# A change to a kernel

A Trainium2 kernel in Tile for eight cores. Each change is traced through the code before it is run; then its result is given, and at the end why.

## The inputs

From the reference program:

~~~python
kernel_name = 'mk_adaln_ffn_d2_seqx_r8_5d6784'
~~~

The reference program's inputs, by name, type and shape, before any split over the cores:

~~~text
x: bfloat16 [128, 32, 512]
cond_128: bfloat16 [128, 128]
fside_S_0: bfloat16 [32]
L0_cond_W0: bfloat16 [128, 128]
L0_cond_b0: bfloat16 [128]
L0_cond_W1: bfloat16 [128, 128]
L0_cond_b1: bfloat16 [128]
L0_cond_W2: bfloat16 [128, 8]
L0_cond_b2: bfloat16 [8]
L0_cond_weight: bfloat16 [8, 32, 32, 1]
L0_cond_bias_k: bfloat16 [8, 32]
L0_ffn_W_up: bfloat16 [512, 512]
L0_ffn_gate_w: bfloat16 [4, 512]
L0_ffn_expert_bias: bfloat16 [4]
L0_ffn_lora_A: bfloat16 [4, 8, 512]
L0_ffn_lora_B: bfloat16 [4, 512, 8]
L1_cond_weight: bfloat16 [32, 8, 9]
L1_cond_c_weight: bfloat16 [32, 128]
L1_ffn_W_base: bfloat16 [512, 512]
L1_ffn_b_base: bfloat16 [512]
L1_ffn_W_gate: bfloat16 [8, 512]
L1_ffn_A: bfloat16 [8, 16, 512]
L1_ffn_B: bfloat16 [8, 512, 16]
~~~

## The kernel

This version passes the check below.

~~~python
import ml_dtypes
import numpy as np
import concourse.libnrt as libnrt
from concourse import mybir
BF = mybir.dt.bfloat16
F32 = mybir.dt.float32
ALU = mybir.AluOpType
ACTF = mybir.ActivationFunctionType
AX = mybir.AxisListType
PE, DVE, ACT, POOL, SP = (
    mybir.EngineType.PE,
    mybir.EngineType.DVE,
    mybir.EngineType.Activation,
    mybir.EngineType.Pool,
    mybir.EngineType.SP,
)
BANKS = [0, 1, 2, 3, 4, 5, 6, 7, 2, 1, 3, 4, 5, 6, 7, 4, 3, 5, 6, 1, 7, 3, 4, 6, 5, 7, 1, 3, 2, 4, 6, 7, 3, 1, 2, 6, 4, 5, 7, 2, 1, 3, 4, 6, 5, 7, 1, 2, 3, 1, 2, 7, 4, 6, 3, 5, 1, 2, 1, 5, 2, 7, 4]
CONVS = (1, 2, 1)
CONV_OF = (0, 1, 1, 3)
CONV_LEN = (1, 2, 2, 1)
VIA_X = ()
VIA_O = ()
PIECES = [(0, 0, (0, 64)), (0, 0, (64, 128)), (0, 1, (0, 128)), (1, 0, (0, 128)), (1, 1, (0, 128)), (2, 0, (0, 128)), (2, 1, (0, 128)), (3, 0, (0, 128)), (3, 1, (0, 64)), (3, 1, (64, 128))]
ORDER = """
spin512 spin512 spin512 spin256 spin256 spin256 spin256 spin128 uT condT condTc uTc0:D rsW spin256 spin256
h1mm uTc1:A GU0 h1 W1f GU1 spin256 spin256 spin256 spin128 h2mm spin128 xT1 W2f h2 lgmm xTc1:A xT0 nm th
xTc0:D spin256 spin128 XWa1 den bkz wk4_0:A rec wk4_1:P XWa0 ex rs sT att XWb0 attlo wk4_2:P w36c:D wk4_3:D
attT sTc:A rs36 XG0 attTc XWc0:D xT2 rs36c:A XGc0:A aggmm0 rsWc xTc2:D lT aggmm1 agg0 lTc:A aggbmm GL XG1 agg1
ccwT XWb1 aggb ccwTc GS XGc1:A Z0 aggc2 XWc1:A xT3 aggc0 zs0 zmb Z1 xTc3:A zx0 XWa2 zm0 wd zs1 zT0 zx1 XG2
ctxmm M0 zTc0:D zm1 aggc3 ctxc D0 cwT XGc2:A aggc1 zT1 Z2 x1_0 XWb2 zs2 x1b0:P C0_0 zTc1:D XWc2:A zx2 C0_1 zm2
C0_2 C0_3 zT2 XG3 M1 y2_0_0:A y2_0_3:D y2_0_2:A D1 y2_0_1:D zTc2:A M2 XGc3:D y1_0_0 D2 x1_1 XWa3 Z3 y1_0_1
x1b1:P hg0_0 x1_2 hg0_1 XWb3 m8_0 zs3 C1_0 nb0 x1b2:P mk0 XWc3:A zx3 C1_1 zm3 u0 C1_2 rt0 zT3 C1_3 hw0 zTc3:A
hwT0 M3 y2_1_1:A y2_1_0:D D3 y2_1_2:A y2_1_3:D Ba0 hTc0:A y1_1_0 y2_2_3:A y2_2_0:A Bb0 x1_3 y2_2_1:A y2_2_2:A
OD0 y1_1_1 hg1_0 o0_0 hg1_1 C3_0 m8_1 mk1 Ba1 nb1 o0_1 u1 Bb1 rt1 hw1 y1_2_0 hwT1 C3_1 C3_2 hTc1:D hg2_0
y1_2_1 OD1 hg2_1 o1_0 C3_3 m8_2 nb2 mk2 o1_1 u2 rt2 hw2 Ba2 y2_3_0:A y2_3_1:D y2_3_2:A y2_3_3:D hwT2 Bb2
hTc2:A y1_3_0 OD2 y1_3_1 hg3_0 o2_0 spin256 hg3_1 Ba3 m8_3 mk3 Bb3 nb3 o2_1 u3 rt3 hw3 x1b3:D spin256 spin256
spin256 spin128 hwT3 hTc3:D spin256 spin256 spin128 OD3 o3_0 o3_1
"""
def input_shard_spec():
    batch = ("core_a", "core_b", "hbm")
    return {
        "x": (batch, None, None),
        "cond_128": (batch, None),
        "L0_ffn_W_up": (batch, None),
        "L0_ffn_lora_B": (None, batch, None),
        "L1_ffn_W_base": (batch, None),
        "L1_ffn_W_gate": (batch, None),
        "L1_ffn_A": (batch, None, None),
        "L1_ffn_B": (None, batch, None),
    }
def _constants():
    p = np.arange(128)
    ident = np.eye(128)
    gm = (p[:, None] % 32) // 8 == np.arange(4)[None, :]
    return np.concatenate([ident, gm], axis=1).astype(ml_dtypes.bfloat16)
def kernel(tc, ins, outs):
    nc = tc.nc
    out = outs[0]
    groups = [list(range(8))]
    def D(name):
        h = ins[name]
        return h[tuple(slice(None) for _ in h.shape)]
    table = nc.inline_tensor(_constants(), name="own_consts")
    with tc.sbuf_pool(name="w", bufs=1) as wp, tc.sbuf_pool(name="a", bufs=1) as ap, tc.psum_pool(
        name="ps", bufs=1
    ) as pp:
        osb = [wp.tile([128, 512], BF, name=f"osb{t}") for t in range(4)]
        recv = [wp.tile([128, 8, 256], BF, name=f"recv{n}") for n in range(len(PIECES))]
        cut = [(t, slice(*rows), slice(256 * c, 256 * c + 256)) for t, c, rows in PIECES]
        gathered = [wp.tile([128, 8, n], BF, name=f"gathered{k}") for k, n in enumerate((128, 128, 128, 328))]
        with tc.collective(
            replica_groups=groups, shared_outs=[r[:] for r in recv + gathered], sems=len(cut) + len(gathered)
        ) as cc:
            with tc.manual_schedule(engines={PE, ACT, DVE, POOL}):
                body(tc, nc, D, table, wp, ap, pp, osb, cc, gathered, cc.sems[len(cut) :])
            rows_of = out[:, :, :].rearrange("(r t i) c h -> t (i c) r h", r=8, t=4, i=4)
            for arm in tc.SwitchCoreId([POOL, SP], n=128):
                phys = int(arm)
                rank = arm.logical % 8
                root = libnrt.logical_to_physical_core_id(arm.logical - rank, 0)
                assert root // 8 == phys // 8
                if rank == 0:
                    total = 0
                    for r in range(1, 8):
                        src = libnrt.logical_to_physical_core_id(arm.logical + r, 0)
                        total += bin(libnrt.get_dma_mask_from_physical(src, phys)).count("1")
                    cc.wait_entry_barrier(synchronizes=[])
                    stored = set()
                    for n, (t, p, s) in enumerate(cut):
                        if t not in stored:
                            stored.add(t)
                            for c in (slice(0, 256), slice(256, 512)) if t == 0 else (slice(0, 512),):
                                nc.sync.dma_start(rows_of[t][:, 0, c], osb[t][:, c])
                        cc.wait_inc(cc.sems[n], total, acquire=[recv[n][p]])
                        nc.sync.dma_start(rows_of[t][p, 1:8, s], recv[n][p, 1:8, :])
                else:
                    mask = libnrt.get_dma_mask_from_physical(phys, root)
                    for n, (t, p, s) in enumerate(cut):
                        cc.remote_dma(
                            recv[n][p, rank, :],
                            osb[t][p, s],
                            remote_sem=cc.sems[n],
                            pid=root % 8,
                            routing_id=arm.pa.rid,
                            dma_engine_mask=mask,
                        )
def body(tc, nc, D, table, wp, ap, pp, osb, cc, gathered, gsems):
    te, ve, se, gp = nc.tensor, nc.vector, nc.scalar, nc.gpsimd
    def W(shape, dt, name):
        return wp.tile(shape, dt, name=name)
    banks = iter(BANKS)
    def bank(shape, dt=F32):
        n = next(banks)
        return pp.tile(shape, dt, name=f"bank{n}", offset=2048 * n)
    def tmp(shape, dt, name, bufs=2):
        return ap.tile(shape, dt, name=name, tag=name, bufs=bufs)
    cst = W([128, 132], BF, "cst")
    cond = W([128, 128], BF, "cond")
    W0, W1 = W([128, 128], BF, "W0"), W([128, 128], BF, "W1")
    W2 = W([128, 8], BF, "W2")
    b0, b1 = W([128, 1], BF, "b0"), W([128, 1], BF, "b1")
    b2 = W([128, 8], BF, "b2")
    wk = W([16, 32, 32], BF, "wk")
    bk = W([16, 32], BF, "bk")
    bkz = W([16, 640], BF, "bkz")
    x = [W([128, 2, 512], BF, f"x{h}") for h in range(2)]
    rows_u = W([128, 512], BF, "rows_u")
    rows_s = W([128, 512], BF, "rows_s")
    rows_l = W([128, 128], BF, "rows_l")
    eb = W([128, 36], BF, "eb")
    cw = W([128, 72], BF, "cw")
    ccw = W([128, 128], BF, "ccw")
    fs = W([128, 1], BF, "fs")
    bb = W([128, 512], BF, "bb")
    ones = W([128, 128], BF, "ones")
    ones = W([128, 128], BF, "ones")
    ve.memset(cond[:], 0.0)
    ve.memset(ones[:], 1.0)
    ve.memset(rows_u[64:128, :], 0.0)
    ve.memset(b2[:], 0.0)
    ve.memset(eb[:], 0.0)
    ve.memset(rows_l[:], 0.0)
    ve.memset(rows_s[64:128, :], 0.0)
    ve.memset(ccw[:], 0.0)
    ve.memset(bkz[:], 0.0)
    xv = D("x").rearrange("(t i) c h -> (i c) t h", t=4)
    wkv = D("L0_cond_weight").rearrange("k o i u -> k o (i u)").unsqueeze(0).to_broadcast([2, 8, 32, 32])
    sp = nc.sync
    sp.dma_start(cst[:], table[:, :])
    sp.dma_start(rows_u[0:64, :], D("L0_ffn_W_up"))
    sp.dma_start(cond[0:16, :], D("cond_128"))
    sp.dma_start(W0[:], D("L0_cond_W0"))
    sp.dma_start(W1[:], D("L0_cond_W1"))
    sp.dma_start(x[0][:], xv[:, 0:2, :])
    sp.dma_start(W2[:], D("L0_cond_W2"))
    sp.dma_start(wk[:], wkv)
    sp.dma_start(rows_s[81:113, :], D("L0_ffn_lora_A").rearrange("e r h -> (e r) h"))
    sp.dma_start(rows_s[113:117, :], D("L0_ffn_gate_w"))
    sp.dma_start(rows_s[0:64, :], D("L1_ffn_W_base"))
    sp.dma_start(rows_s[64:80, :], D("L1_ffn_A").rearrange("e r h -> (e r) h"))
    sp.dma_start(rows_s[80:81, :], D("L1_ffn_W_gate"))
    sp.dma_start(x[1][:], xv[:, 2:4, :])
    sp.dma_start(
        rows_l[0:64, 0:32].rearrange("p (e r) -> p e r", e=4), D("L0_ffn_lora_B").rearrange("e o r -> o e r")
    )
    sp.dma_start(rows_l[64:128, :].rearrange("p (e r) -> p e r", e=8), D("L1_ffn_B").rearrange("e o r -> o e r"))
    sp.dma_start(cw[:], D("L1_cond_weight").rearrange("o c k -> o (c k)").unsqueeze(0).to_broadcast([4, 32, 72]))
    sp.dma_start(ccw[0:32, :], D("L1_cond_c_weight"))
    sp.dma_start(bb[:], D("L1_ffn_b_base").unsqueeze(0).to_broadcast([128, 512]))
    gp.dma_start(b0[:], D("L0_cond_b0").unsqueeze(1))
    gp.dma_start(b1[:], D("L0_cond_b1").unsqueeze(1))
    gp.dma_start(b2[0:1, :], D("L0_cond_b2").unsqueeze(0))
    gp.dma_start(bk[:], D("L0_cond_bias_k").unsqueeze(0).to_broadcast([2, 8, 32]))
    gp.dma_start(eb[0:1, 32:36], D("L0_ffn_expert_bias").unsqueeze(0))
    gp.dma_start(fs[:], D("fside_S_0").unsqueeze(0).unsqueeze(2).to_broadcast([4, 32, 1]))
    ident = cst[:, 0:128]
    id16 = cst[0:16, 0:16]
    gm = cst[:, 128:132]
    half = W([128, 128], BF, "half")
    ve.memset(half[:], 0.5)
    h2 = W([128, 128], F32, "h2")
    ve.memset(h2[:], 0.0)
    att = W([128, 128], BF, "att")
    ve.memset(att[:], 0.0)
    attT = W([128, 16], BF, "attT")
    warm = W([1, 1], F32, "warm")
    se.activation(warm[:], ones[0:1, 0:1], ACTF.Gelu)
    agg32 = W([128, 4, 128], F32, "agg32")
    agg = W([128, 4, 128], BF, "agg")
    ve.memset(agg32[:], 0.0)
    x1p = []
    for n in CONVS:
        p = W([128, n, 640], BF, f"x1p{len(x1p)}")
        ve.memset(p[:, :, 0:4], 0.0)
        ve.memset(p[:, :, 516:520], 0.0)
        x1p += [(p[:, q, 4:516], p) for q in range(n)]
    wk4 = W([16, 32, 4, 32], BF, "wk4")
    W1f, W2f = W([128, 128], F32, "W1f"), W([128, 8], F32, "W2f")
    zm = [W([128, 128], BF, f"zm{t}") for t in range(4)]
    for t in range(4):
        ve.memset(zm[t][:], 0.0)
    xT = [W([128, 4, 128], BF, f"xT{t}") for t in range(4)]
    w36T = W([128, 4, 36], BF, "w36T")
    send_u = [W([128, 128], BF, f"send_u{h}") for h in range(2)]
    send_l, send_s = W([128, 128], BF, "send_l"), W([128, 328], BF, "send_s")
    all_u, all_l, all_s = gathered[0:2], gathered[2], gathered[3]
    ve.memset(send_s[:].rearrange("p (c o) -> p c o", c=4)[:, :, 81:82], 0.0)
    XW = [W([128, 512], BF, f"XW{t}") for t in range(4)]
    XG = [W([128, 36], F32, f"XG{t}") for t in range(4)]
    x1b = [W([128, 512], BF, f"x1b{t}") for t in range(4)]
    condT = W([128, 16], BF, "condT")
    h1 = W([128, 16], F32, "h1")
    nm, sm, rs = W([128, 1], F32, "nm"), W([128, 1], F32, "sm"), W([128, 1], F32, "rs")
    th, den, ex = W([128, 8], F32, "th0"), W([128, 8], F32, "den"), W([128, 8], F32, "ex")
    aggb = W([128, 4], F32, "aggb")
    rs36 = W([128, 36], F32, "rs36")
    rsw = W([128, 1], F32, "rsw")
    ccwT = W([128, 4, 32], BF, "ccwT")
    ctx = W([128, 16], F32, "ctx")
    wd = W([128, 9, 4, 8], BF, "wd")
    cwT = W([128, 9, 32], BF, "cwT")
    quarter = [slice(32 * i, 32 * i + 32) for i in range(4)]
    busy = bank([128, 512])
    P = {}
    steps = {}
    def step(*names):
        def add(f):
            for n in names:
                steps[n] = f
            return f
        return add
    def spin(cols):
        te.matmul(
            busy[:, 0:cols],
            ones[:],
            ones[:].unsqueeze(1).to_broadcast([128, cols // 128, 128]),
            start=True,
            stop=True,
        )
    def cp(eng, dst, src):
        (se.copy if eng == "A" else gp.tensor_copy if eng == "P" else ve.tensor_copy)(dst, src)
    @step("condT")
    def _():
        P["condT"] = bank([128, 16], BF)
        te.transpose(P["condT"][:], cond[:], cst[:, 0:16])
    @step("condTc")
    def _():
        ve.tensor_copy(condT[:], P["condT"][:])
    @step("h1mm")
    def _():
        P["h1"] = bank([128, 16])
        te.matmul(P["h1"][:], W0[:], condT[:], start=True, stop=True)
    @step("h1")
    def _():
        se.activation(h1[:], P["h1"][:], ACTF.Gelu, bias=b0[:])
    @step("W1f")
    def _():
        ve.tensor_copy(W1f[:], W1[:])
    @step("h2mm")
    def _():
        P["h2"] = bank([128, 16])
        te.matmul(P["h2"][:], W1f[:], h1[:], start=True, stop=True)
    @step("h2")
    def _():
        se.activation(h2[:, 0:16], P["h2"][:], ACTF.Gelu, bias=b1[:])
    @step("W2f")
    def _():
        se.mul(W2f[:], W2[:], 0.5)
    @step("lgmm")
    def _():
        P["lg"] = bank([128, 8])
        te.matmul(P["lg"][:], half[:], b2[:], start=True, stop=False)
        te.matmul(P["lg"][:], h2[:], W2f[:], start=False, stop=True)
    @step("nm")
    def _():
        ve.tensor_reduce(nm[:], P["lg"][:], op=ALU.max, axis=AX.X, negate=True)
    @step("th")
    def _():
        se.activation(th[:], P["lg"][:], ACTF.Tanh, bias=nm[:])
    @step("den")
    def _():
        ve.tensor_scalar(den[:], th[:], -1.0, 1.0, ALU.mult, ALU.add)
    @step("rec")
    def _():
        ve.reciprocal(den[:], den[:])
    @step("ex")
    def _():
        ve.scalar_tensor_tensor(ex[:], th[:], 1.0, den[:], ALU.add, ALU.mult, accum_out=sm[:])
    @step("rs")
    def _():
        ve.reciprocal(rs[:], sm[:])
    @step("att")
    def _():
        ve.tensor_scalar(att[:, 0:8], ex[:], rs[:], None, ALU.mult)
    @step("attlo")
    def _():
        ve.scalar_tensor_tensor(att[:, 8:16], ex[:], rs[:], att[:, 0:8], ALU.mult, ALU.subtract)
    @step("attT")
    def _():
        P["att"] = bank([128, 16], BF)
        te.transpose(P["att"][:], att[:], cst[:, 0:16])
    @step("attTc")
    def _():
        ve.tensor_copy(attT[:], P["att"][:])
    @step("wk4_0", "wk4_1", "wk4_2", "wk4_3")
    def _(n, e):
        o = slice(8 * int(n[-1]), 8 * int(n[-1]) + 8)
        cp(e, wk4[:, o], wk[:, o].unsqueeze(2).to_broadcast([16, 8, 4, 32]))
    @step("bkz")
    def _():
        gp.tensor_copy(
            bkz[:].rearrange("p (i q) -> p i q", q=160)[:, :, 0:32], bk[:].unsqueeze(1).to_broadcast([16, 4, 32])
        )
    @step("aggmm0", "aggmm1")
    def _(n):
        h = int(n[-1])
        P["pw", h] = bank([128, 16, 16])
        for o in range(16):
            te.matmul(
                P["pw", h][:, o, :], wk4[:, 16 * h + o].rearrange("p i c -> p (i c)"), attT[0:16, :], start=True, stop=True
            )
    @step("aggbmm")
    def _():
        P["pb"] = bank([128, 4])
        for i in range(4):
            te.matmul(
                P["pb"][:],
                bkz[:, 128 * i : 128 * i + 128],
                attT[0:16, :].rearrange("p (t i) -> p i t", i=4)[:, i],
                start=i == 0,
                stop=i == 3,
            )
    @step("agg0", "agg1")
    def _(n):
        h = int(n[-1])
        for i, g in enumerate(quarter):
            cp(
                "DA"[h],
                agg32[g, :, 32 * i + 16 * h : 32 * i + 16 * h + 16],
                P["pw", h][g].rearrange("p o (t i) -> p i t o", i=4)[:, i],
            )
    @step("aggb")
    def _():
        ve.tensor_copy(aggb[:], P["pb"][:])
    @step("aggc0", "aggc1", "aggc2", "aggc3")
    def _(n):
        t = int(n[-1])
        gp.tensor_copy(agg[:, t, :], agg32[:, t, :])
    @step("zmb")
    def _():
        for t in range(4):
            gp.tensor_copy(zm[t][:, 32:33], aggb[:, t : t + 1])
    @step("rs36")
    def _():
        P["pr"] = bank([128, 36])
        for hc in range(4):
            te.matmul(P["pr"][:], ones[:], w36T[:, hc, :], start=hc == 0, stop=hc == 3)
    @step("rs36c")
    def _(n, e):
        cp(e, rs36[:], P["pr"][:])
    @step("xT0", "xT1", "xT2", "xT3")
    def _(n):
        t = int(n[-1])
        P[n] = bank([128, 4, 128], BF)
        for hc in range(4):
            te.transpose(P[n][:, hc, :], x[t // 2][:, t % 2, hc * 128 : hc * 128 + 128], ident)
    @step("xTc0", "xTc1", "xTc2", "xTc3")
    def _(n, e):
        t = int(n[-1])
        cp(e, xT[t][:], P[f"xT{t}"][:])
    @step("uT")
    def _():
        P["u"] = bank([128, 4, 64], BF)
        for hc in range(4):
            te.transpose(P["u"][:, hc, :], rows_u[:, hc * 128 : hc * 128 + 128], cst[:, 0:64])
    @step("uTc0", "uTc1")
    def _(n, e):
        h = int(n[-1])
        cp(e, send_u[h][:].rearrange("p (c o) -> p c o", c=2), P["u"][:, 2 * h : 2 * h + 2, :])
    @step("w36c")
    def _(n, e):
        cp(e, w36T[:], P["s"][:, :, 81:117])
    def gather(k, dst, src):
        inc = cc.remote_dma_broadcast_einops(dst[:], src[:], remote_sem=gsems[k], repeat="R p f -> S p R f")
        cc.wait_inc(gsems[k], inc, acquire=[dst[:]])
    @step("GU0", "GU1")
    def _(n):
        h = int(n[-1])
        gather(h, all_u[h], send_u[h])
    @step("rsW")
    def _():
        ve.tensor_reduce(rsw[0:64, :], rows_u[0:64, :], op=ALU.add, axis=AX.X)
    @step("rsWc")
    def _():
        gp.tensor_copy(rows_l[0:64, 32:33], rsw[0:64, :])
    @step("lT")
    def _():
        P["l"] = bank([128, 128], BF)
        te.transpose(P["l"][:], rows_l[:], ident)
    @step("lTc")
    def _(n, e):
        cp(e, send_l[:], P["l"][:])
    @step("GL")
    def _():
        gather(2, all_l, send_l)
    @step("sT")
    def _():
        P["s"] = bank([128, 4, 128], BF)
        for hc in range(4):
            te.transpose(P["s"][:, hc, 0:117], rows_s[:, hc * 128 : hc * 128 + 128], cst[:, 0:117])
    @step("sTc")
    def _(n, e):
        cp(e, send_s[:].rearrange("p (c o) -> p c o", c=4)[:, :, 0:81], P["s"][:, :, 0:81])
    @step("GS")
    def _():
        gather(3, all_s, send_s)
    @step("ccwT")
    def _():
        P["ccw"] = bank([128, 32], BF)
        te.transpose(P["ccw"][:], ccw[:], cst[:, 0:32])
    @step("ccwTc")
    def _():
        ve.tensor_copy(ccwT[:], P["ccw"][:].unsqueeze(1).to_broadcast([128, 4, 32]))
    @step("wd")
    def _():
        gp.tensor_tensor(
            wd[:],
            cw[:].rearrange("p (c k) -> p k c", k=9).unsqueeze(2).to_broadcast([128, 9, 4, 8]),
            gm.unsqueeze(1).unsqueeze(3).to_broadcast([128, 9, 4, 8]),
            ALU.mult,
        )
    @step("cwT")
    def _():
        ve.transpose(cwT[:].rearrange("p a b -> p (a b)"), wd[:].rearrange("p a b c -> p (a b c)"))
    @step("ctxmm")
    def _():
        P["ctx"] = bank([128, 16])
        te.matmul(P["ctx"][:], ccwT[:].rearrange("p j o -> p (j o)"), condT[:], start=True, stop=True)
    @step("ctxc")
    def _():
        se.activation(ctx[:], P["ctx"][:], ACTF.Identity, bias=fs[:])
    T4 = range(4)
    @step(*[f"XG{t}" for t in T4])
    def _(n):
        t = int(n[-1])
        P[n] = bank([128, 36])
        for hc in range(4):
            te.matmul(P[n][:], xT[t][:, hc, :], w36T[:, hc, :], start=hc == 0, stop=hc == 3)
    @step(*[f"XGc{t}" for t in T4])
    def _(n, e):
        t = int(n[-1])
        cp(e, XG[t][:], P[f"XG{t}"][:])
    @step(*[f"XWa{t}" for t in T4], *[f"XWb{t}" for t in T4])
    def _(n):
        t, h = int(n[-1]), "ab".index(n[2])
        if h == 0:
            P["XW", t] = bank([128, 512])
        for q in range(2):
            te.matmul(
                P["XW", t][:],
                xT[t][:, 2 * h + q, :],
                all_u[h][:, :, 64 * q : 64 * q + 64],
                start=h + q == 0,
                stop=h + q == 2,
            )
    @step(*[f"XWc{t}" for t in T4])
    def _(n, e):
        t = int(n[-1])
        cp(e, XW[t][:], P["XW", t][:])
    @step(*[f"Z{t}" for t in T4])
    def _(n):
        t = int(n[-1])
        P[n] = bank([128, 36])
        te.matmul(P[n][:], ones[:], eb[:], start=True, stop=False)
        te.matmul(P[n][:], agg32[:, t, :], XG[t][:], start=False, stop=True)
    @step(*[f"zs{t}" for t in T4])
    def _(n):
        t = int(n[-1])
        P[n] = tmp([128, 36], F32, "zs")
        ve.scalar_tensor_tensor(P[n][:], rs36[:], aggb[:, t : t + 1], P[f"Z{t}"][:], ALU.mult, ALU.add)
    @step(*[f"zx{t}" for t in T4])
    def _(n):
        t = int(n[-1])
        P[n] = tmp([128, 1], F32, "m")
        ve.tensor_reduce(P[n][:], P[f"zs{t}"][:, 32:36], op=ALU.max, axis=AX.X)
    @step(*[f"zm{t}" for t in T4])
    def _(n):
        t = int(n[-1])
        zs = P[f"zs{t}"]
        ve.scalar_tensor_tensor(
            zm[t][:, 0:32].rearrange("p (e r) -> p e r", r=8),
            zs[:, 32:36].unsqueeze(2).to_broadcast([128, 4, 8]),
            P[f"zx{t}"][:],
            zs[:, 0:32].rearrange("p (e r) -> p e r", r=8),
            ALU.is_ge,
            ALU.mult,
        )
    @step(*[f"zT{t}" for t in T4])
    def _(n):
        t = int(n[-1])
        P[n] = bank([128, 128], BF)
        te.transpose(P[n][:], zm[t][:], ident)
    @step(*[f"zTc{t}" for t in T4])
    def _(n, e):
        t = int(n[-1])
        P[n] = tmp([128, 128], BF, "zT")
        cp(e, P[n][:], P[f"zT{t}"][:])
    @step(*[f"M{t}" for t in T4])
    def _(n):
        t = int(n[-1])
        P[n] = bank([128, 512])
        te.matmul(P[n][:], agg[:, t, :], XW[t][:], start=True, stop=False)
        if t in VIA_X:
            te.matmul(P[n][:], ident, x[t // 2][:, t % 2, :], start=False, stop=False)
    @step(*[f"D{t}" for t in T4])
    def _(n):
        t = int(n[-1])
        te.matmul(P[f"M{t}"][:], P[f"zTc{t}"][:], all_l[:, :, 0:64], start=False, stop=True)
    @step(*[f"x1_{t}" for t in T4])
    def _(n):
        t = int(n[-1])
        if t in VIA_X:
            se.copy(x1p[t][0], P[f"M{t}"][:])
        else:
            ve.tensor_tensor(x1p[t][0], P[f"M{t}"][:], x[t // 2][:, t % 2, :], ALU.add)
    @step(*[f"x1b{t}" for t in T4])
    def _(n, e):
        t = int(n[-1])
        (gp if e == "P" else ve).tensor_tensor(x1b[t][:], x1p[t][0], bb[:], ALU.add)
    @step(*[f"C{t}_{s}" for t in T4 for s in range(4)])
    def _(n):
        t, s = int(n[1]), int(n[3])
        c, xp = CONV_LEN[t], x1p[t][1]
        if s == 0:
            P["C", t] = [bank([128, c, 128]) for i in range(4)]
        for k in ((0, 1, 2), (3, 4), (5, 6), (7, 8))[s]:
            for i, g in enumerate(quarter):
                for j in range(4):
                    te.matmul(
                        P["C", t][i][32 * j : 32 * j + 32, :, :],
                        cwT[g, k, :],
                        xp[g, :, 32 * j + k : 32 * j + k + 512].rearrange("p n (b r) -> p n b r", r=128)[:, :, :, 0:32],
                        start=k == 0,
                        stop=k == 8,
                        tile_position=(32 * i, 32 * j),
                    )
    @step(*[f"y2_{t}_{i}" for t in T4 for i in range(4)])
    def _(n, e):
        t, i = int(n[3]), int(n[5])
        f = CONV_OF[t]
        if ("y2", t) not in P:
            P["y2", t] = tmp([128, 4, 4, 32], BF, "y2")
        dst = P["y2", t][:, :, i, :]
        src = P["C", f][i][:, t - f, :].rearrange("p (b r) -> p b r", r=32)
        bias = ctx[:, 4 * t + i : 4 * t + i + 1]
        if e == "A":
            se.activation(dst, src, ACTF.Identity, bias=bias)
        else:
            ve.tensor_scalar(dst, src, bias, None, ALU.add)
    @step(*[f"y1_{t}_{h}" for t in T4 for h in range(2)])
    def _(n):
        t, h = int(n[3]), int(n[5])
        if h == 0:
            P[f"y1_{t}"] = tmp([128, 4, 128], BF, "y1", 4)
        b = slice(2 * h, 2 * h + 2)
        ve.transpose(
            P[f"y1_{t}"][:, b].rearrange("p b q -> p (b q)"), P["y2", t][:, b].rearrange("p b i r -> p (b i r)")
        )
    @step(*[f"hg{t}_{h}" for t in T4 for h in range(2)])
    def _(n):
        t, h = int(n[2]), int(n[4])
        if h == 0:
            P[f"hg{t}"] = bank([128, 8, 17])
        for j in (2 * h, 2 * h + 1):
            te.matmul(
                P[f"hg{t}"][:],
                P[f"y1_{t}"][:, j, :],
                all_s[:, :, 82 * j + 64 : 82 * j + 81],
                start=j == 0,
                stop=j == 3,
            )
    @step(*[f"m8_{t}" for t in T4])
    def _(n):
        t = int(n[-1])
        P[n] = tmp([128, 8], F32, "m8")
        ve.max(P[n][:], P[f"hg{t}"][:, :, 16])
    @step(*[f"mk{t}" for t in T4])
    def _(n):
        t = int(n[-1])
        P[n] = tmp([128, 8], F32, "mk")
        ve.tensor_scalar(P[n][:], P[f"hg{t}"][:, :, 16], P[f"m8_{t}"][:, 1:2], 0.5, ALU.is_ge, ALU.mult)
    @step(*[f"nb{t}" for t in T4])
    def _(n):
        t = int(n[-1])
        P[n] = tmp([128, 1], F32, "nb")
        m8 = P[f"m8_{t}"]
        ve.tensor_scalar(P[n][:], m8[:, 0:1], m8[:, 1:2], -0.5, ALU.add, ALU.mult)
    @step(*[f"u{t}" for t in T4])
    def _(n):
        t = int(n[-1])
        P[n] = tmp([128, 8], F32, "u")
        se.activation(P[n][:], P[f"hg{t}"][:, :, 16], ACTF.Tanh, bias=P[f"nb{t}"][:])
    @step(*[f"rt{t}" for t in T4])
    def _(n):
        t = int(n[-1])
        P[n] = tmp([128, 8], F32, "rt")
        ve.scalar_tensor_tensor(P[n][:], P[f"u{t}"][:], 1.0, P[f"mk{t}"][:], ALU.add, ALU.mult)
    @step(*[f"hw{t}" for t in T4])
    def _(n):
        t = int(n[-1])
        P[n] = tmp([128, 8, 16], BF, "hw")
        ve.tensor_tensor(
            P[n][:],
            P[f"hg{t}"][:, :, 0:16],
            P[f"rt{t}"][:].unsqueeze(2).to_broadcast([128, 8, 16]),
            ALU.mult,
        )
    @step(*[f"hwT{t}" for t in T4])
    def _(n):
        t = int(n[-1])
        P[n] = bank([128, 128], BF)
        te.transpose(P[n][:], P[f"hw{t}"][:].rearrange("p e r -> p (e r)"), ident)
    @step(*[f"hTc{t}" for t in T4])
    def _(n, e):
        t = int(n[-1])
        P[n] = tmp([128, 128], BF, "hT")
        cp(e, P[n][:], P[f"hwT{t}"][:])
    @step(*[f"Ba{t}" for t in T4], *[f"Bb{t}" for t in T4])
    def _(n):
        t, h = int(n[-1]), "ab".index(n[1])
        if h == 0:
            P["B", t] = bank([128, 512])
        for j in (2 * h, 2 * h + 1):
            te.matmul(
                P["B", t][:], P[f"y1_{t}"][:, j, :], all_s[:, :, 82 * j : 82 * j + 64], start=j == 0, stop=False
            )
        if h and t in VIA_O:
            te.matmul(P["B", t][:], ident, x1b[t][:], start=False, stop=False)
    @step(*[f"OD{t}" for t in T4])
    def _(n):
        t = int(n[-1])
        te.matmul(P["B", t][:], P[f"hTc{t}"][:], all_l[:, :, 64:128], start=False, stop=True)
    @step(*[f"o{t}_{c}" for t in T4 for c in range(2)])
    def _(n):
        t, c = int(n[1]), int(n[3])
        s = slice(256 * c, 256 * c + 256)
        if t in VIA_O:
            se.copy(osb[t][:, s], P["B", t][:, s])
        else:
            ve.tensor_tensor(osb[t][:, s], P["B", t][:, s], x1b[t][:, s], ALU.add)
    for name in ORDER.split():
        name, _, eng = name.partition(":")
        if name.startswith("spin"):
            spin(int(name[4:]))
        else:
            f = steps[name]
            f(*(name, eng)[: f.__code__.co_argcount])
~~~

## The check

Each version is built for the chip and then run in the instruction-level simulator with its race detector on. The run must end, and the outputs must be finite and agree with the reference within bounds. A version can fail by a data race, a semaphore race, a deadlock, NaN or inf, wrong values, a read of memory that it has not written, or a refusal by the build. The simulator fills memory that was never written with NaN and refuses most reads of bytes that still belong to an earlier tile. Tile gives a tile its slot at its first write; tiles of one tag take their slots in the order in which the code first writes them, while other ready work may be reordered; a deadlock over slots is found when the kernel is built. The race detector takes semaphore waits and drains, with what follows from them, as order. Queue order serves between TensorE's matmuls and transposes, except in the row-tile case below; on another engine it does not order a compute instruction's write after an earlier compute instruction's read, whatever the distance. It also counts as data races, when nothing orders them, two engines on one PSUM bank and 32-partition quadrant, reads included; two matmuls from different row tiles of one tiling mode into one bank and quadrant; and two Pool instructions in which different Q7 cores both read or both write the same 16 partitions, the cores being counted from each operand's start partition. A wait on an engine's compute instruction covers its earlier compute instructions. Most reads of SBUF or PSUM bytes last written under another tensor's name are refused, padding included.

## Change 1, to the kernel above

~~~diff
--- before.py
+++ after.py
@@ -14,27 +14,29 @@
     mybir.EngineType.Pool,
     mybir.EngineType.SP,
 )
-BANKS = [0, 1, 2, 3, 4, 5, 6, 7, 2, 1, 3, 4, 5, 6, 7, 4, 3, 5, 6, 1, 7, 3, 4, 6, 5, 7, 1, 3, 2, 4, 6, 7, 3, 1, 2, 6, 4, 5, 7, 2, 1, 3, 4, 6, 5, 7, 1, 2, 3, 1, 2, 7, 4, 6, 3, 5, 1, 2, 1, 5, 2, 7, 4]
+BANKS = [0, 1, 2, 3, 4, 5, 6, 7, 2, 3, 1, 4, 5, 6, 7, 4, 2, 5, 1, 6, 7, 2, 4, 1, 2, 5, 4, 7, 6, 1, 5, 4, 3, 1, 7, 6, 5, 2, 4, 3, 1, 7, 6, 2, 5, 3, 7, 1, 1, 3, 5, 2, 7, 4, 1, 6, 3, 4, 2, 7, 5, 2, 4]
 CONVS = (1, 2, 1)
 CONV_OF = (0, 1, 1, 3)
 CONV_LEN = (1, 2, 2, 1)
 VIA_X = ()
-VIA_O = ()
+VIA_O = (3,)
+SPLIT_Z = (1, 2, 3)
 PIECES = [(0, 0, (0, 64)), (0, 0, (64, 128)), (0, 1, (0, 128)), (1, 0, (0, 128)), (1, 1, (0, 128)), (2, 0, (0, 128)), (2, 1, (0, 128)), (3, 0, (0, 128)), (3, 1, (0, 64)), (3, 1, (64, 128))]
 ORDER = """
-spin512 spin512 spin512 spin256 spin256 spin256 spin256 spin128 uT condT condTc uTc0:D rsW spin256 spin256
-h1mm uTc1:A GU0 h1 W1f GU1 spin256 spin256 spin256 spin128 h2mm spin128 xT1 W2f h2 lgmm xTc1:A xT0 nm th
-xTc0:D spin256 spin128 XWa1 den bkz wk4_0:A rec wk4_1:P XWa0 ex rs sT att XWb0 attlo wk4_2:P w36c:D wk4_3:D
-attT sTc:A rs36 XG0 attTc XWc0:D xT2 rs36c:A XGc0:A aggmm0 rsWc xTc2:D lT aggmm1 agg0 lTc:A aggbmm GL XG1 agg1
-ccwT XWb1 aggb ccwTc GS XGc1:A Z0 aggc2 XWc1:A xT3 aggc0 zs0 zmb Z1 xTc3:A zx0 XWa2 zm0 wd zs1 zT0 zx1 XG2
-ctxmm M0 zTc0:D zm1 aggc3 ctxc D0 cwT XGc2:A aggc1 zT1 Z2 x1_0 XWb2 zs2 x1b0:P C0_0 zTc1:D XWc2:A zx2 C0_1 zm2
-C0_2 C0_3 zT2 XG3 M1 y2_0_0:A y2_0_3:D y2_0_2:A D1 y2_0_1:D zTc2:A M2 XGc3:D y1_0_0 D2 x1_1 XWa3 Z3 y1_0_1
-x1b1:P hg0_0 x1_2 hg0_1 XWb3 m8_0 zs3 C1_0 nb0 x1b2:P mk0 XWc3:A zx3 C1_1 zm3 u0 C1_2 rt0 zT3 C1_3 hw0 zTc3:A
-hwT0 M3 y2_1_1:A y2_1_0:D D3 y2_1_2:A y2_1_3:D Ba0 hTc0:A y1_1_0 y2_2_3:A y2_2_0:A Bb0 x1_3 y2_2_1:A y2_2_2:A
-OD0 y1_1_1 hg1_0 o0_0 hg1_1 C3_0 m8_1 mk1 Ba1 nb1 o0_1 u1 Bb1 rt1 hw1 y1_2_0 hwT1 C3_1 C3_2 hTc1:D hg2_0
-y1_2_1 OD1 hg2_1 o1_0 C3_3 m8_2 nb2 mk2 o1_1 u2 rt2 hw2 Ba2 y2_3_0:A y2_3_1:D y2_3_2:A y2_3_3:D hwT2 Bb2
-hTc2:A y1_3_0 OD2 y1_3_1 hg3_0 o2_0 spin256 hg3_1 Ba3 m8_3 mk3 Bb3 nb3 o2_1 u3 rt3 hw3 x1b3:D spin256 spin256
-spin256 spin128 hwT3 hTc3:D spin256 spin256 spin128 OD3 o3_0 o3_1
+spin512 spin512 spin512 spin256 spin256 spin256 spin256 spin128 uT condT uTc0:A condTc rsW spin256 spin256
+h1mm GU0 h1 uTc1:D W1f GU1 spin256 spin256 spin256 spin128 h2mm spin128 xT0 W2f h2 lgmm xTc0:A xT1 nm th
+xTc1:D spin256 spin128 XWa0 den bkz wk4_0:A rec wk4_1:P XWa1 ex rs sT att XWb0 attlo w36c:A wk4_3:D wk4_2:A
+attT attTc spin256 spin128 xT2 XWc0:D rsWc aggmm0 xTc2:A aggbmm aggmm1 agg0 sTc:A wd lT ccwT agg1 XG0 aggb XG2
+lTc:D xT3 XGc0:A GL cwT rs36 Z0 aggc2 ccwTc rs36c:A xTc3:A aggc1 XG1 XWa2 zs0 aggc3 XGc2:D zmb XGc1:A XGl2 XG3
+zx0 XWb1 zm0 aggc0 XGl1 al2:P XGc3:D zT0 ctxmm XGl3 M0 GS zTc0:A Z2 XWc1:A al1:P D0 zs2 al3:P XWb2 ctxc x1_0
+Z1 Z3 XWc2:A zx2 zs1 x1b0:P C0_0 zs3 C0_1 zx1 zm2 C0_2 zm1 C0_3 zT2 zT1 y2_0_0:A y2_0_1:D XWa3 y2_0_2:A
+y2_0_3:D zTc1:A zTc2:D M2 y1_0_0 D2 zx3 hg0_0 y1_0_1 M1 x1_2 D1 hg0_1 Ba0 x1_1 x1b2:P m8_0 spin256 spin128
+C1_0 nb0 mk0 zm3 u0 x1b1:P C1_1 C1_2 rt0 hw0 C1_3 hwT0 Bb0 y2_1_2:A y2_1_1:D y2_1_3:A y2_1_0:D y2_2_2:A hTc0:D
+y1_1_0 y2_2_1:A spin256 spin128 OD0 y2_2_0:A zT3 XWb3 y1_1_1 y2_2_3:A o0_0 hg1_0 hg1_1 y1_2_0 XWc3:A Ba1 m8_1
+zTc3:D mk1 M3 nb1 o0_1 D3 u1 y1_2_1 hg2_0 rt1 spin256 spin128 hg2_1 hw1 m8_2 spin256 spin128 hwT1 x1_3 Bb1
+hTc1:A OD1 mk2 nb2 C3_0 u2 o1_0 C3_1 C3_2 rt2 hw2 o1_1 spin256 spin256 spin256 hwT2 C3_3 x1b3:D hTc2:A Ba2
+y2_3_3:A y2_3_2:D y2_3_1:A y2_3_0:D Bb2 y1_3_0 OD2 y1_3_1 hg3_0 o2_0 hg3_1 Ba3 m8_3 nb3 Bb3 mk3 o2_1 u3 rt3
+hw3 spin256 spin128 hwT3 hTc3:D spin256 spin256 spin128 OD3 o3_0 o3_1
 """
 def input_shard_spec():
     batch = ("core_a", "core_b", "hbm")
@@ -206,7 +208,9 @@
     all_u, all_l, all_s = gathered[0:2], gathered[2], gathered[3]
     ve.memset(send_s[:].rearrange("p (c o) -> p c o", c=4)[:, :, 81:82], 0.0)
     XW = [W([128, 512], BF, f"XW{t}") for t in range(4)]
-    XG = [W([128, 36], F32, f"XG{t}") for t in range(4)]
+    XG = [W([128, 36], BF if t in SPLIT_Z else F32, f"XG{t}") for t in range(4)]
+    XGl = [W([128, 36], BF, f"XGl{t}") for t in range(4)]
+    aggl = W([128, 4, 128], BF, "aggl")
     x1b = [W([128, 512], BF, f"x1b{t}") for t in range(4)]
     condT = W([128, 16], BF, "condT")
     h1 = W([128, 16], F32, "h1")
@@ -450,6 +454,14 @@
     def _(n, e):
         t = int(n[-1])
         cp(e, XG[t][:], P[f"XG{t}"][:])
+    @step(*[f"XGl{t}" for t in T4])
+    def _(n):
+        t = int(n[-1])
+        ve.tensor_tensor(XGl[t][:], P[f"XG{t}"][:], XG[t][:], ALU.subtract)
+    @step(*[f"al{t}" for t in T4])
+    def _(n, e):
+        t = int(n[-1])
+        (gp if e == "P" else ve).tensor_tensor(aggl[:, t, :], agg32[:, t, :], agg[:, t, :], ALU.subtract)
     @step(*[f"XWa{t}" for t in T4], *[f"XWb{t}" for t in T4])
     def _(n):
         t, h = int(n[-1]), "ab".index(n[2])
@@ -472,7 +484,12 @@
         t = int(n[-1])
         P[n] = bank([128, 36])
         te.matmul(P[n][:], ones[:], eb[:], start=True, stop=False)
-        te.matmul(P[n][:], agg32[:, t, :], XG[t][:], start=False, stop=True)
+        if t in SPLIT_Z:
+            te.matmul(P[n][:], agg[:, t, :], XG[t][:], start=False, stop=False)
+            te.matmul(P[n][:], agg[:, t, :], XGl[t][:], start=False, stop=False)
+            te.matmul(P[n][:], aggl[:, t, :], XG[t][:], start=False, stop=True)
+        else:
+            te.matmul(P[n][:], agg32[:, t, :], XG[t][:], start=False, stop=True)
     @step(*[f"zs{t}" for t in T4])
     def _(n):
         t = int(n[-1])
~~~

### Trace

1. The hunks, in order.
 - `BANKS` is rewritten from its tenth entry on; it still opens with bank 0 for `busy`.
 - `VIA_O = (3,)` puts x1b3 into the PSUM of `Bb3` and makes `o3_*` a `se.copy`. `SPLIT_Z = (1, 2, 3)` is new.
 - `ORDER` is rewritten.
 - `XG1..3` become BF; `XGl0..3` (72 bytes each) and `aggl` (1024 bytes) are added.
 - Steps `XGl{t}` (DVE, PSUM minus SBUF) and `al{t}` (Pool or DVE) are added.
 - `Z{t}` gets three bf16 matmuls for t in 1..3.

2. Bank assignment, walked through the new `ORDER`. 0 busy; uT 1; condT 2; h1mm 3; h2mm 4; xT0 5; lgmm 6; xT1 7; XWa0 2; XWa1 3; sT 1; attT 4; xT2 5; aggmm0 6; aggbmm 7; aggmm1 4; lT 2; ccwT 5; XG0 1; XG2 6; xT3 2; rs36 4; Z0 1; XG1 2; XWa2 5; XG3 4; zT0 7.
 The names behind those entries are `2,3,1,4,5,6,7,4,2,5,1,6,7,2,4,1,2,5,4,7`. uT and condT come in the order of the text, `uT condT`: 1, 2. Entry 5 is read by xT0 because `xT0 W2f h2 lgmm` puts xT0 first.

3. Is any bank retaken while its old tile still has a reader later in the text? A late reader would make the new tile's first write wait or block.
 - 2: condT is read by condTc, then XWa0 by XWc0 (`xT2 XWc0:D`), then lT. lT is read by `lTc:D`, which stands before xT3 (2). xT3 is read by `xTc3:A`, before XG1 (2).
 - 3: h1 is read before XWa1, whose reader is `XWc1:A`.
 - 1: uT's readers uTc0 and uTc1 come before sT. P["s"] is read by `w36c:A` and `sTc:A`, both before XG0. XG0 is read by `XGc0:A`, before Z0.
 - 4: h2's reader is before attT; attTc before aggmm1; agg1 before rs36; `rs36c:A` before XG3.
 - 5: xTc0 before xT2; `xTc2:A` before ccwT; ccwTc before XWa2.
 - 6: lg is read by nm and th, before aggmm0; agg0 before XG2.
 - 7: xTc1 before aggbmm; aggb before zT0.

4. Continuing: ctxmm 6; M0 1; Z2 5; Z1 4; Z3 3.
 - ctxmm on 6 follows XG2, whose readers `XGc2:D` and `XGl2` are earlier.
 - M0 on 1 follows Z0, read by zs0 earlier.
 - Z2 on 5 follows XWa2: `XWb2 ctxc x1_0 Z1 Z3 XWc2:A` places XWc2 after Z2, so this needs an exact count.
 The text reads `XGl3 M0 GS zTc0:A Z2 XWc1:A`, with XWb2 after `zs2 al3:P`. If Z2 took bank 5 while XW2 was live, that would be fatal.

5. Recount from the literal list, by index: 0:0, 1:1, 2:2, 3:3, 4:4, 5:5, 6:6, 7:7, 8:2, 9:3, 10:1, 11:4, 12:5, 13:6, 14:7, 15:4, 16:2, 17:5, 18:1, 19:6, 20:7, 21:2, 22:4, 23:1, 24:2, 25:5, 26:4, 27:7, 28:6, 29:1, 30:5.
 The calls from index 14 are aggbmm 7, aggmm1 4, lT 2, ccwT 5, XG0 1, XG2 6, then xT3 at 20 = 7, rs36 at 21 = 2, Z0 at 22 = 4, XG1 at 23 = 1, XWa2 at 24 = 2, XG3 at 25 = 5, zT0 at 26 = 4, ctxmm at 27 = 7, M0 at 28 = 6, Z2 at 29 = 1, Z1 at 30 = 5. Step 2 skipped 6 and 7, so its tail and steps 3–4 from xT3 on are replaced.
 - xT3 on 7: aggb is earlier.
 - rs36 on 2: `lTc:D` is earlier.
 - Z0 on 4: agg1 is earlier.
 - XG1 on 1: `XGc0:A` is earlier.
 - XWa2 on 2: `rs36c:A` is earlier.
 - XG3 on 5: ccwTc is earlier.
 - zT0 on 4: zs0 is earlier.
 - ctxmm on 7: `xTc3:A` is earlier.
 - M0 on 6: XGc2 and XGl2 are earlier.
 - Z2 on 1: `XGc1:A` and `XGl1` are earlier.
 - Z1 on 5: `XGc3:D` and `XGl3` are earlier.

6. From index 31 the list is 4,3,1,7,6,5,2,4,3,1,7,6,2,5,3,7,1,1,3,5,2,7,4,1,6,3,4,2,7,5,2,4.
 - Z3 4, after zTc0.
 - C0 3,1,7,6: 3 after XWc1; 1 after zs2; 7 after ctxc; 6 after x1_0.
 - zT2 5, after zs1. zT1 2, after XWc2. XWa3 4, after zs3.
 - M2 3: its reader in C0 is y2_0_0, earlier. hg0 1, after y2_0_1. M1 7, after y2_0_2. Ba0 6, after y2_0_3.
 - C1 2,5,3,7: zTc1, zTc2, x1_2 and x1_1 are all earlier.
 - hwT0 1: it follows `hw0`, and u0 is earlier. zT3 1, after `hTc0:D`.
 - hg1 3: C1 bank i=2 is read by y2_1_2 and `y2_2_2:A`, earlier. Ba1 5 (i=1): `y2_2_1:A` is earlier. M3 2 (i=0): `y2_2_0:A` is earlier. hg2 7 (i=3): `y2_2_3:A` is earlier.
 - hwT1 4: XWc3 is earlier. C3 1,6,3,4: zTc3, o0_1, hw1 and hTc1 are earlier.
 - hwT2 2, after x1_3. Ba2 7, after hw2. hg3 5, after o1_1.
 - Ba3 2, after hTc2. hwT3 4, after `y2_3_3:A`.
 The list ends exactly.

7. Producer before reader.
 - `Z2` reads agg2 (aggc2), aggl2, XG2 and XGl2. In the text `al2:P` precedes Z2. `al1:P` and `al3:P` precede `Z1 Z3`, and aggc1 and aggc3 precede them.
 - `XGl2` follows `XGc2:D`, `XGl1` follows `XGc1:A`, and `XGl3` follows `XGc3:D`.
 - `XG0` needs w36T: `w36c:A` is earlier. `Z0` needs rs36 only in zs0, after rs36c. zm needs `zmb` before zT0.
 - M0 needs aggc0, earlier, and XWc0.
 - `lT` needs rsWc, earlier. `C0_0` needs cwT: `wd`, then `cwT`. wk4_0, _1, _2 and _3 all precede aggmm0.
 - Is all_s gathered before hg0? GS stands before it. `D0` uses GL.

8. Could the gather order matter across cores? GU0, GU1, GL, GS each have their own `gsems[k]`, and the relative order is unchanged on every core. send_s is written by `sTc:A` before `GS`; send_u[1] by `uTc1:D` before GU1.

9. Same-engine and tag hazards.
 - zs has bufs=2; first writes run zs0, zs2, zs1, zs3. zs1 takes zs0's slot, whose last reader zm0 is earlier. zs3 takes zs2's, whose readers are zx2 (earlier than zs3) and `zm2`, which stands after `C0_1 zx1`, later than zs3 in the text.
 That is on DVE: `zs3 C0_1 zx1 zm2`. With a manual schedule, zs3 would wait for zm2 behind it on the same queue. Is zs really two slots deep? `tmp([128, 36], F32, "zs")` takes the default `bufs=2`, so yes.

10. Replay of the text: `... x1_0 Z1 Z3 XWc2:A zx2 zs1 x1b0:P C0_0 zs3 C0_1 zx1 zm2 C0_2 zm1`. At zs3 the live zs tiles are zs2 (zm2 still to read) and zs1 (zx1 and zm1 still to read). zs0 is dead. The third live tile needs a slot that only zm2 frees. zm2 is a DVE instruction placed behind zs3 on the DVE queue, and `tc.manual_schedule(engines={PE, ACT, DVE, POOL})` names DVE, so nothing printed lets zm2 overtake.
 The passing order keeps at most two: `zs1 zT0 zx1 ... zm1` precedes `zs2`, and zm0 precedes zs1. There the third never overlaps.

11. Other tags.
 - "m" has bufs=2: zx0, zx2, zx1, zx3. zx3 comes after zm2, which is fine.
 - "zT": zTc0, zTc1, zTc2. zTc2 takes zTc0's slot, with D0 earlier. zTc3 comes with D2 and D1 earlier.
 - "y2": tiles 0, 1, 2. y2_2 takes y2_0's slot, its reader y1_0_1 being earlier. y2_3 follows y1_1.
 - "hT", "hw" and "m8" turn over in pairs.

12. New operands. `XGl` reads one PSUM tensor and one SBUF tensor on DVE, which is legal. `al` on Pool is SBUF only. Z's bf16 matmuls follow a bf16 `ones`/`eb` matmul in one group, and the hi/lo split keeps the precision. `o3` through `se.copy` reads PSUM into BF, and x1b3 is written before Bb3.

13. Weighing. Banks, producers and operands close. The zs tag does not: zs3's first write needs zs2's slot while zm2, its last reader, is queued behind zs3 on DVE. That is certain on every schedule that keeps the written DVE order, and it is a slot cycle that should be found when the kernel is built. The forecast is a deadlock.

Verdict before the run: it deadlocks (chance of passing: 5 in 100).

### Result

The version deadlocked.

~~~text
concourse.bass_interp.DeadlockException: Deadlock detected!
Tile zs_566 (needed by I-567, InstTensorScalarPtr from kernel.py::497) is waiting for a slot of tag 'zs' (without tag= or offset=, a tile's tag is its name) of pool 'a' (bufs=2); all of that tag's slots are held by zs_491, zs_511.
If the tiles on a line above must be live at the same time, raise bufs= for their tag or give some of them another tag.
Core 0, ins I-601, InstTensorReduce from kernel.py::502 deadlocked waiting for instruction I-567, InstTensorScalarPtr from kernel.py::497 to start in instruction I-601
Core 0, ins I-602, InstTensorScalarPtr from kernel.py::507 deadlocked waiting for instruction I-601, InstTensorReduce from kernel.py::502 to start in instruction I-602
Core 0, ins I-635, InstTensorScalarPtr from kernel.py::507 deadlocked waiting for instruction I-601, InstTensorReduce from kernel.py::502 to complete in instruction I-635
Core 0, ins I-635, InstTensorScalarPtr from kernel.py::507 deadlocked waiting for instruction I-602, InstTensorScalarPtr from kernel.py::507 to start in instruction I-635
Core 0, ins I-669, InstMatmult from kernel.py::519 deadlocked waiting for instruction I-602, InstTensorScalarPtr from kernel.py::507 to complete in instruction I-669
Core 0, ins I-671, InstMatmult from kernel.py::519 deadlocked waiting for instruction I-635, InstTensorScalarPtr from kernel.py::507 to complete in instruction I-671
Core 0, ins I-671, InstMatmult from kernel.py::519 deadlocked waiting for instruction I-669, InstMatmult from kernel.py::519 to start in instruction I-671
Core 0, ins I-674, InstTensorScalarPtr from kernel.py::576 deadlocked waiting for instruction I-635, InstTensorScalarPtr from kernel.py::507 to start in instruction I-674
Core 0, ins I-676, InstMatmult from kernel.py::471 deadlocked waiting for instruction I-671, InstMatmult from kernel.py::519 to start in instruction I-676
Core 0, ins I-677, InstMatmult from kernel.py::471 deadlock
~~~

## Trying a fix

Steps 9 and 10 found this: zs_566, written by I-567, is zs3; holders zs_491 and zs_511 are zs2 and zs1; I-602 is zm2. The rewritten ORDER needs three slots. A third buffer keeps that order; no other tag needs one. The message's end is cut.

~~~diff
--- before.py
+++ after.py
@@ -494,5 +494,5 @@
     def _(n):
         t = int(n[-1])
-        P[n] = tmp([128, 36], F32, "zs")
+        P[n] = tmp([128, 36], F32, "zs", 3)
         ve.scalar_tensor_tensor(P[n][:], rs36[:], aggb[:, t : t + 1], P[f"Z{t}"][:], ALU.mult, ALU.add)
     @step(*[f"zx{t}" for t in T4])
~~~

zs0 is dead after zm0, so at zs3 only zs2, zs1 and zs3 are live, and three slots hold them. Tag m still needs two, since zm2 precedes zx3. The cost is 144 bytes per partition before padding. The deadlock hid the numerical result: the bf16 split in Z1 to Z3 might change a close expert choice. That risk is small, because both low parts are kept. Chance of passing: 90 in 100.

The patched version passed the check.

The run confirms that three slots for tag `zs` end the deadlock, and that no second fault in the bf16 split or elsewhere stood behind it for the check; the patched version was not run on a chip. The patch cures the fault for the check. It keeps the new `ORDER` and the whole change, and gives up only the space of one more `zs` slot. The code shows no other tag to mend.

## Why change 1 failed

A tile's first write waits while all slots of its tag are held, and `manual_schedule` keeps the written order on DVE. A slot freed only by a later DVE instruction is therefore never freed. The rule comes from the message together with the code's order. The earlier kernel used the same two slots but ran zm0 before zs1, zm1 before zs2 and zm2 before zs3.

On a chip. The build stops while the instructions are being ordered, so no program exists and nothing reaches a chip.

The trace in hindsight. The forecast was right. Step 10 decided it: zs2 and zs1 are live at zs3, with their last readers behind it on DVE. Its "a slot that only zm2 frees" is too narrow, since zm1 would free the slot of zs1; zm1 also stands behind zs3.

Step 2's tail is false from xT3 on: "xT3 2; rs36 4; Z0 1; XG1 2; XWa2 5; XG3 4; zT0 7" should be 7, 2, 4, 1, 2, 5, 4. Steps 3 and 4 carry it on, with "ctxmm 6; M0 1; Z2 5; Z1 4; Z3 3" for 7, 6, 1, 5, 4. Step 5 corrects these, and step 6 corrects Z3. Step 5's "Step 2 skipped 6 and 7" is false as well: step 2 gave XG2 its 6 and skipped only the 7 at index 20.

No second fault was named, and the pass of the patched version, with identical banks and operands, settles the simulator doubts over those.

To carry over. When an `ORDER` under a manual schedule is rewritten, replay each tag's first writes and last readers: with `bufs=2`, a third first write must not come, on its engine, before something that the release of each of the two held tiles still waits for: a last reader, or an instruction that such a reader on another engine needs.
